# A change to a kernel

A Trainium2 kernel in Tile for eight cores. Each change is traced through the code before it is run; then its result is given, and at the end why.

## The reference

~~~python
import numpy as np
import jax
import jax.numpy as jnp
def _softmax(x, axis=-1):
    return jax.nn.softmax(x, axis=axis)
def _gelu(x):
    return jax.nn.gelu(x, approximate=True)
def _silu(x):
    return jax.nn.silu(x)
def _sigmoid(x):
    return jax.nn.sigmoid(x)
def _layernorm(x, axis=-1, eps=1e-05):
    m = jnp.mean(x, axis=axis, keepdims=True)
    v = jnp.var(x, axis=axis, keepdims=True)
    return (x - m) / jnp.sqrt(v + eps)
def _scatter_add(tgt, idx, src, axis=0):
    return tgt.at[idx].add(src)
def _segment_sum(src, seg, n):
    return jax.ops.segment_sum(src, seg, n)
kernel_name = 'mk_prb_d1_jaxref_r4_178328'
def setup_float32(seed: int=0):
    np.random.seed(seed)
    _w = jnp.asarray
    def _L0_attn_setup():
        import jax, jax.numpy as jnp
        import numpy as np
        B, T, C = (64, 64, 256)
        N_HEAD, HEAD_SIZE, KV_RANK = (16, 64, 128)
        BLOCK_SIZE = 64
        key = jax.random.key(0)
        ks = jax.random.split(key, 5)
        HD = N_HEAD * HEAD_SIZE
        def init(k, shape):
            fan_in = shape[0]
            bound = 1.0 / np.sqrt(fan_in)
            return jax.random.uniform(k, shape, jnp.float32, -bound, bound)
        return {'x': jax.random.normal(ks[0], (B, T, C), jnp.float32), 'w_kv_down': init(ks[1], (C, KV_RANK)), 'w_kv_up': init(ks[2], (KV_RANK, 2 * HD)), 'w_q': init(ks[3], (C, HD)), 'w_out': init(ks[4], (HD, C))}
    _L0_attn_in = _L0_attn_setup()
    def _L0_ffn_setup():
        import jax, jax.numpy as jnp
        import numpy as np
        H = 256
        I = 128
        E = 8
        K = 2
        SI = I * 2
        B, S = (2, 256)
        def _mlp(x, gw, uw, dw):
            return jax.nn.silu(x @ gw.T) * (x @ uw.T) @ dw.T
        key = jax.random.key(0)
        ks = jax.random.split(key, 9)
        s = 0.02
        return {'x': jax.random.normal(ks[0], (B, S, H), jnp.float32), 'gate_w': jax.random.normal(ks[1], (E, H), jnp.float32) * s, 'lb_bias': jnp.zeros((E,), jnp.float32), 'expert_gate_w': jax.random.normal(ks[2], (E, I, H), jnp.float32) * s, 'expert_up_w': jax.random.normal(ks[3], (E, I, H), jnp.float32) * s, 'expert_down_w': jax.random.normal(ks[4], (E, H, I), jnp.float32) * s, 'shared_gate_w': jax.random.normal(ks[5], (SI, H), jnp.float32) * s, 'shared_up_w': jax.random.normal(ks[6], (SI, H), jnp.float32) * s, 'shared_down_w': jax.random.normal(ks[7], (H, SI), jnp.float32) * s}
    _L0_ffn_in = _L0_ffn_setup()
    _d = {'L0_attn_x': _L0_attn_in['x'], 'L0_attn_w_kv_down': _L0_attn_in['w_kv_down'], 'L0_attn_w_kv_up': _L0_attn_in['w_kv_up'], 'L0_attn_w_q': _L0_attn_in['w_q'], 'L0_attn_w_out': _L0_attn_in['w_out'], 'L0_ffn_gate_w': _L0_ffn_in['gate_w'], 'L0_ffn_lb_bias': _L0_ffn_in['lb_bias'], 'L0_ffn_expert_gate_w': _L0_ffn_in['expert_gate_w'], 'L0_ffn_expert_up_w': _L0_ffn_in['expert_up_w'], 'L0_ffn_expert_down_w': _L0_ffn_in['expert_down_w'], 'L0_ffn_shared_gate_w': _L0_ffn_in['shared_gate_w'], 'L0_ffn_shared_up_w': _L0_ffn_in['shared_up_w'], 'L0_ffn_shared_down_w': _L0_ffn_in['shared_down_w']}
    _x0 = _d['L0_attn_x']
    _d['L0_attn_x'] = jax.random.normal(jax.random.fold_in(jax.random.key(0), 1), (8, 512, 256), dtype=_x0.dtype)
    del _x0
    return _d
def reference_float32(L0_attn_x, L0_attn_w_kv_down, L0_attn_w_kv_up, L0_attn_w_q, L0_attn_w_out, L0_ffn_gate_w, L0_ffn_lb_bias, L0_ffn_expert_gate_w, L0_ffn_expert_up_w, L0_ffn_expert_down_w, L0_ffn_shared_gate_w, L0_ffn_shared_up_w, L0_ffn_shared_down_w):
    def _L0_attn_ref(x, w_kv_down, w_kv_up, w_q, w_out):
        import jax, jax.numpy as jnp
        import numpy as np
        B, T, C = (64, 64, 256)
        N_HEAD, HEAD_SIZE, KV_RANK = (16, 64, 128)
        BLOCK_SIZE = 64
        Bx, Tx, Cx = x.shape
        HD = N_HEAD * HEAD_SIZE
        latent_kv = x @ w_kv_down
        kv = latent_kv @ w_kv_up
        k, v = (kv[..., :HD], kv[..., HD:])
        k = k.reshape(Bx, Tx, N_HEAD, HEAD_SIZE)
        v = v.reshape(Bx, Tx, N_HEAD, HEAD_SIZE)
        q = (x @ w_q).reshape(Bx, Tx, N_HEAD, HEAD_SIZE)
        scale = HEAD_SIZE ** (-0.5)
        att = jnp.einsum('bqhd,bkhd->bhqk', q, k) * scale
        causal = jnp.tril(jnp.ones((Tx, Tx), dtype=bool))
        att = jnp.where(causal, att, -jnp.inf)
        att = jax.nn.softmax(att, axis=-1)
        y = jnp.einsum('bhqk,bkhd->bqhd', att, v)
        y = y.reshape(Bx, Tx, HD)
        return y @ w_out
    def _L0_ffn_ref(x, gate_w, lb_bias, expert_gate_w, expert_up_w, expert_down_w, shared_gate_w, shared_up_w, shared_down_w):
        import jax, jax.numpy as jnp
        import numpy as np
        H = 256
        I = 128
        E = 8
        K = 2
        SI = I * 2
        B, S = (2, 256)
        def _mlp(x, gw, uw, dw):
            return jax.nn.silu(x @ gw.T) * (x @ uw.T) @ dw.T
        b, s, h = x.shape
        xf = x.reshape(-1, h)
        logits = xf @ gate_w.T + lb_bias
        scores = jax.nn.sigmoid(logits.astype(jnp.float32))
        topw, topi = jax.lax.top_k(scores, K)
        topw = (topw / (topw.sum(-1, keepdims=True) + 1e-08)).astype(x.dtype)
        out = jnp.zeros_like(xf)
        for e in range(E):
            m = topi == e
            sel = m.any(axis=-1)
            cnt = m.sum()
            wmean = (topw * m).sum() / jnp.maximum(cnt, 1).astype(topw.dtype)
            y = _mlp(xf, expert_gate_w[e], expert_up_w[e], expert_down_w[e])
            out = out + jnp.where(sel[:, None], y * wmean, jnp.zeros((), x.dtype))
        out = out.reshape(b, s, h)
        out = out + _mlp(x, shared_gate_w, shared_up_w, shared_down_w)
        return out
    x = L0_attn_x
    xn = _layernorm(x, axis=-1)
    x = x + _L0_attn_ref(xn, L0_attn_w_kv_down, L0_attn_w_kv_up, L0_attn_w_q, L0_attn_w_out) + _L0_ffn_ref(xn, L0_ffn_gate_w, L0_ffn_lb_bias, L0_ffn_expert_gate_w, L0_ffn_expert_up_w, L0_ffn_expert_down_w, L0_ffn_shared_gate_w, L0_ffn_shared_up_w, L0_ffn_shared_down_w)
    return x
_drawn_inputs = setup_float32
def setup_float32(seed=0):
    import zlib
    import numpy as np
    out = dict(_drawn_inputs(seed))
    spreads = {'L0_ffn_lb_bias': (0.0, 0.8)}
    factors = {'L0_attn_w_q': 32.606,
     'L0_ffn_gate_w': 7.838,
     'L0_ffn_expert_gate_w': 6.781,
     'L0_ffn_expert_up_w': 6.696,
     'L0_ffn_expert_down_w': 6.707,
     'L0_ffn_shared_gate_w': 3.38,
     'L0_ffn_shared_up_w': 3.345,
     'L0_ffn_shared_down_w': 3.349,
     'L0_attn_w_kv_down': 4.183,
     'L0_attn_w_kv_up': 3.732,
     'L0_attn_w_out': 3.748}
    for name, (base, spread) in spreads.items():
        noise = np.random.default_rng([zlib.crc32(name.encode()), seed]).standard_normal(out[name].shape)
        drawn = base * np.exp(spread * noise) if base else spread * noise
        out[name] = jnp.asarray(drawn.astype(out[name].dtype))
    for name, factor in factors.items():
        out[name] = (out[name] * factor).astype(out[name].dtype)
    return out
def setup_inputs():
    return {k: jnp.asarray(v).astype(jnp.bfloat16) for k, v in setup_float32(0).items()}
def reference(**inputs):
    out = reference_float32(**{k: v.astype(jnp.float32) for k, v in inputs.items()})
    return jax.tree.map(lambda v: v.astype(jnp.bfloat16), out)
~~~

## The kernel

This version passes the check below.

~~~python
import ml_dtypes
import numpy as np
import concourse.bass as bass
import concourse.tile as tile
from concourse import mybir
F32 = mybir.dt.float32
F16 = mybir.dt.float16
BF = mybir.dt.bfloat16
ALU = mybir.AluOpType
ACTF = mybir.ActivationFunctionType
AX = mybir.AxisListType
P = 128
NEG = -1.0e30
BIG = 60000.0
ORDER = (3, 1, 0, 2)
THIRDS = (0, 43, 86, 128)
ALL = [list(range(8))]
def _mask_factors():
    left = np.zeros((64, 2, 128), np.float32)
    right = np.zeros((64, 2, 64), np.float32)
    r = np.arange(64)
    right[:, :, :] = np.where(r[None, :] > r[:, None], NEG, 0.0)[:, None, :]
    left[r, 0, r] = 1.0
    left[r[:63], 1, 64 + r[:63]] = 1.0
    left[63, 1, 0:64] = 1.0
    right[63, 1, :] = NEG
    both = np.concatenate([left.reshape(64, -1), right.reshape(64, -1)], axis=1)
    return np.concatenate([both, both], axis=0).astype(ml_dtypes.bfloat16)
def _max_factors():
    left = np.zeros((64, 8, 3, 128), np.float16)
    for i in range(8):
        left[i, i] = 1.0
    for f in range(3):
        c0, c1 = THIRDS[f], THIRDS[f + 1]
        for k in range(c0 + 1, c1):
            left[8 + k - c0 - 1, :, f, k] = BIG
        left[8 + c1 - c0 - 1, :, f, c1:] = BIG
    return left.reshape(64, -1)
def _mask_columns():
    right = np.zeros((128, 2, 64), np.float16)
    for f in range(3):
        c0, c1 = THIRDS[f], THIRDS[f + 1]
        for q in range(c0, c1):
            for k in range(c0 + 1, c1):
                if k > q:
                    right[q, :, 8 + k - c0 - 1] = -BIG
            right[q, :, 8 + c1 - c0 - 1] = -BIG
    return right.reshape(128, 128)
def input_shard_spec():
    eight = ("core_a", "core_b", "hbm")
    return {
        "L0_attn_x": (eight, None, None),
        "L0_ffn_expert_gate_w": (eight, None, None),
        "L0_ffn_expert_up_w": (eight, None, None),
        "L0_ffn_expert_down_w": (eight, None, None),
        "L0_ffn_shared_gate_w": (eight, None),
        "L0_ffn_shared_up_w": (eight, None),
        "L0_ffn_shared_down_w": (eight, None),
    }
def kernel(tc: tile.TileContext, ins: dict, outs: list) -> None:
    with tc.manual_schedule(engines={mybir.EngineType.PE}):
        _body(tc, ins, outs)
def _body(tc, ins, outs):
    nc = tc.nc
    out = outs[0]
    x_d = ins["L0_attn_x"]
    with (
        tc.sbuf_pool(name="const", bufs=1) as cp,
        tc.sbuf_pool(name="work", bufs=2) as wp,
        tc.psum_pool(name="pu", bufs=4) as pu,
    ):
        x_sb = cp.tile([P, 4, 256], BF, name="x_sb")
        xr = x_d[0].rearrange("(t p) c -> p t c", p=P)
        wd = cp.tile([P, 2, 128], BF, name="wd")
        gw = cp.tile([8, 256], BF, name="gw")
        wgu = cp.tile([P, 2, 256], BF, name="wgu")
        wdn = cp.tile([P, 2, 128], BF, name="wdn")
        wsh = cp.tile([32, 3, 256], BF, name="wsh")
        wq = cp.tile([P, 2, 1024], BF, name="wq")
        wup = cp.tile([P, 2048], BF, name="wup")
        lb = cp.tile([P, 8], BF, name="lb")
        cst = cp.tile([P, 2 * 192], BF, name="cst")
        sm = cp.tile([P, 8, 3, P], F16, name="sm")
        wo = cp.tile([P, 8, 256], BF, name="wo")
        nc.vector.memset(lb[:], 0.0)
        nc.sync.dma_start(out=x_sb[:, 0:2], in_=xr[:, 0:2])
        nc.sync.dma_start(out=x_sb[:, 2:4], in_=xr[:, 2:4])
        for k, nm in enumerate(("gate", "up", "down")):
            nc.sync.dma_start(out=wsh[:, k], in_=ins[f"L0_ffn_shared_{nm}_w"][:, :])
        nc.sync.dma_start(out=wd[:], in_=ins["L0_attn_w_kv_down"].rearrange("(k p) r -> p k r", p=P))
        nc.gpsimd.dma_start(out=gw[:], in_=ins["L0_ffn_gate_w"][:, :])
        wqr = ins["L0_attn_w_q"].rearrange("(k p) r -> p k r", p=P)
        nc.sync.dma_start(out=wq[:, :, 0:512], in_=wqr[:, :, 0:512])
        nc.sync.dma_start(out=wup[:, 0:1024], in_=ins["L0_attn_w_kv_up"][:, 0:1024])
        nc.sync.dma_start(out=lb[0:1, :], in_=ins["L0_ffn_lb_bias"].rearrange("(o e) -> o e", o=1))
        nc.sync.dma_start(out=wup[:, 1024:2048], in_=ins["L0_attn_w_kv_up"][:, 1024:2048])
        nc.sync.dma_start(out=wq[:, :, 512:1024], in_=wqr[:, :, 512:1024])
        minus1 = cp.tile([P, 8], F32, name="minus1")
        nc.gpsimd.memset(minus1[:], -1.0)
        warm = cp.tile([P, 512], BF, name="warm")
        nc.vector.memset(warm[:], 0.0)
        idb = cp.tile([P, P], BF, name="idb")
        id16 = cp.tile([P, P], F16, name="id16")
        for t in (idb, id16):
            nc.gpsimd.memset(t[:], 0.0)
            nc.gpsimd.affine_select(out=t[:], in_=t[:], compare_op=ALU.not_equal, fill=1.0, base=0,
                                    pattern=[[-1, P]], channel_multiplier=1)
        m_l = cst[:, 0:256].rearrange("p (f c) -> p f c", f=2)
        m_r = cst[:, 256:384].rearrange("p (f c) -> p f c", f=2)
        eps = cp.tile([P, 1], F32, name="eps")
        nc.vector.memset(eps[:], 1e-5)
        sdum = cp.tile([P, 1], F32, name="sdum")
        nc.scalar.activation(out=sdum[:], in_=eps[:], func=ACTF.Sqrt)
        nc.scalar.dma_start(out=wgu[:, 0], in_=ins["L0_ffn_expert_gate_w"][0])
        nc.scalar.dma_start(out=wgu[:, 1], in_=ins["L0_ffn_expert_up_w"][0])
        nc.scalar.dma_start(out=wdn[:], in_=ins["L0_ffn_expert_down_w"][0].rearrange("(b h) i -> h b i", b=2))
        onesm = cp.tile([P, P], F16, name="onesm")
        nc.vector.memset(onesm[:], 1.0)
        mneg = []
        for k in range(4):
            mneg.append(cp.tile([P, P], F16, name=f"mneg{k}"))
        def warmup(n):
            pwm = pu.tile([P, 2, 512], F32, name="pwm", tag="u")
            for _ in range(n):
                nc.tensor.matmul(pwm[:, 0, :], warm[:, 0:P], warm[:], start=True, stop=True)
        warmup(8)
        warmup(1)
        gwT = cp.tile([P, 2, 8], BF, name="gwT")
        pg = pu.tile([P, 2, 8], BF, name="pg", tag="u")
        for c in range(2):
            nc.tensor.transpose(pg[:, c, :], gw[:, c * P:(c + 1) * P], idb[0:8, 0:8])
        nc.vector.tensor_copy(out=gwT[:], in_=pg[:])
        xnT = cp.tile([P, 2, 512], F16, name="xnT")
        mv = cp.tile([P, 4, 2], F32, name="mv")
        rstd = cp.tile([P, 4, 1], F32, name="rstd")
        xn = cp.tile([P, 4, 256], F16, name="xn")
        for hf in range(2):
            ts = slice(hf * 2, hf * 2 + 2)
            for t in (hf * 2, hf * 2 + 1):
                st = wp.tile([P, 6], F32, name="st", bufs=4)
                nc.vector.bn_stats(out=st[:], in_=x_sb[:, t, :])
                nc.vector.bn_aggr(out=mv[:, t, :], in_=st[:])
            std = wp.tile([P, 2, 1], F32, name="std")
            nc.scalar.activation(out=std[:], in_=mv[:, ts, 1:2], func=ACTF.Sqrt, bias=eps[:])
            nc.vector.reciprocal(out=rstd[:, ts], in_=std[:])
        for hf in range(2):
            pxt = pu.tile([P, 2, 256], F16, name="pxt", tag="u")
            for tt in range(2):
                t = hf * 2 + tt
                nc.vector.tensor_scalar(xn[:, t, :], x_sb[:, t, :], mv[:, t, 0:1], rstd[:, t, 0:1],
                                        ALU.subtract, ALU.mult)
                for c in range(2):
                    nc.tensor.transpose(pxt[:, c, tt * P:(tt + 1) * P], xn[:, t, c * P:(c + 1) * P], id16[:])
            if hf == 0:
                nc.scalar.copy(out=xnT[:, :, 0:256], in_=pxt[:])
            else:
                nc.vector.tensor_copy(out=xnT[:, :, 256:512], in_=pxt[:])
        nc.scalar.activation(out=sdum[:], in_=xnT[:, 0, 255:256], func=ACTF.Exp, scale=0.0)
        row0 = cp.tile([P, P], BF, name="row0")
        nc.vector.memset(row0[:], 0.0)
        nc.vector.memset(row0[0:1, :], 1.0)
        tri = cp.tile([P, 8, 8], F32, name="tri")
        nc.gpsimd.memset(tri[:], 0.0)
        nc.gpsimd.affine_select(out=tri[:], in_=tri[:], compare_op=ALU.is_ge, fill=1.0, base=0,
                                pattern=[[-1, 8], [1, 8]], channel_multiplier=0)
        selb = cp.tile([P, 4, 8], BF, name="selb")
        sel64 = cp.tile([P, 8, P], F16, name="sel64")
        nc.gpsimd.memset(sel64[:], 0.0)
        for b in (0, 64):
            v = sel64[b:b + 64]
            nc.gpsimd.affine_select(out=v, in_=v, compare_op=ALU.not_equal, fill=1.0, base=0,
                                    pattern=[[-1, 8], [0, P]], channel_multiplier=1)
        vaug = cp.tile([P, 4, 16, 65], F16, name="vaug")
        nc.vector.memset(vaug[:, :, :, 64:65], 1.0)
        wall = cp.tile([P, 8, 960], BF, name="wall")
        wshT = cp.tile([P, 4, 256], BF, name="wshT")
        def own_weights():
            pwt = pu.tile([P, 960], BF, name="pwt", tag="u")
            for k in range(2):
                for c in range(2):
                    o = k * 256 + c * P
                    nc.tensor.transpose(pwt[:, o:o + P], wgu[:, k, c * P:(c + 1) * P], idb[:])
            for b in range(2):
                nc.tensor.transpose(pwt[:, 512 + b * P:512 + (b + 1) * P], wdn[:, b, :], idb[:])
            for k in range(3):
                for c in range(2):
                    o = 768 + k * 64 + c * 32
                    nc.tensor.transpose(pwt[:, o:o + 32], wsh[:, k, c * P:(c + 1) * P], idb[0:32, 0:32])
            wown = cp.tile([P, 960], BF, name="wown")
            nc.vector.tensor_copy(out=wown[:], in_=pwt[:])
            with tc.collective(replica_groups=ALL, shared_outs=[wall[:]], sems=1) as cc:
                (rs,) = cc.sems
                inc = cc.remote_dma_broadcast_einops(wall[:], wown[:], remote_sem=rs, repeat="R p f -> S p R f")
                cc.wait_inc(rs, inc, acquire=[wall[:]])
            mcol = nc.inline_tensor(_mask_columns(), name="mask_columns")
            mxf = nc.inline_tensor(_max_factors(), name="max_factors")
            for first in (cst[0:1, 0:1], wo[0:1, 0, 0:1], sm[0:1, 0, 0, 0:1], sm[64:65, 0, 0, 0:1],
                          *(m[0:1, 0:1] for m in mneg)):
                nc.vector.tensor_copy(out=first, in_=wown[0:1, 0:1])
            nc.sync.dma_start(out=cst[:], in_=nc.inline_tensor(_mask_factors(), name="mask_factors")[:, :])
            for k in range(4):
                nc.sync.dma_start(out=mneg[k][:], in_=mcol[:, :])
            for b in (0, 64):
                nc.sync.dma_start(out=sm[b:b + 64].rearrange("p i f k -> p (i f k)"), in_=mxf[:, :])
            nc.sync.dma_start(out=wo[:], in_=ins["L0_attn_w_out"].rearrange("(k p) c -> p k c", p=P))
            for j in range(4):
                nc.gpsimd.tensor_copy(out=wshT[:, j].rearrange("p (r i) -> p r i", r=8),
                                      in_=wall[:, :, 768 + j * 32:768 + (j + 1) * 32])
        own_weights()
        latT = cp.tile([P, 512], F16, name="latT")
        pl = pu.tile([P, 512], F32, name="pl", tag="u")
        for c in range(2):
            nc.tensor.matmul(pl[:], wd[:, c, :], xnT[:, c, :], start=(c == 0), stop=(c == 1))
        nc.vector.tensor_copy(out=latT[:], in_=pl[:])
        qT = cp.tile([P, 8, 512], F16, name="qT")
        kT = cp.tile([P, 8, 512], F16, name="kT")
        def q_unit(i2):
            pq = pu.tile([P, 2, 512], F32, name="pq", tag="u")
            for j in range(2):
                i = i2 * 2 + j
                for c in range(2):
                    nc.tensor.matmul(pq[:, j, :], wq[:, c, i * P:(i + 1) * P], xnT[:, c, :],
                                     start=(c == 0), stop=(c == 1))
            nc.scalar.mul(out=qT[:, i2 * 2:i2 * 2 + 2, :], in_=pq[:], mul=0.125)
        def k_unit(i2):
            pk = pu.tile([P, 2, 512], F32, name="pk", tag="u")
            for j in range(2):
                i = i2 * 2 + j
                nc.tensor.matmul(pk[:, j, :], wup[:, i * P:(i + 1) * P], latT[:], start=True, stop=True)
            if i2 == 3:
                nc.scalar.copy(out=kT[:, i2 * 2:i2 * 2 + 2, :], in_=pk[:])
            else:
                nc.vector.tensor_copy(out=kT[:, i2 * 2:i2 * 2 + 2, :], in_=pk[:])
        def v_unit(t):
            pv = pu.tile([P, 16, 64], F32, name="pv", tag="u")
            for j in range(2):
                nc.tensor.matmul(pv[:, j * 8:(j + 1) * 8, :], latT[:, t * P:(t + 1) * P],
                                 wup[:, 1024 + j * 512:1024 + (j + 1) * 512], start=True, stop=True)
            if t >= 2:
                nc.vector.tensor_copy(out=vaug[:, t, :, 0:64], in_=pv[:])
            else:
                nc.scalar.copy(out=vaug[:, t, :, 0:64], in_=pv[:])
        sc = cp.tile([P, 4, 8], F32, name="sc")
        def logits():
            plg = pu.tile([P, 4, 8], F32, name="plg", tag="u")
            for t in range(4):
                for c in range(2):
                    nc.tensor.matmul(plg[:, t, :], xnT[:, c, t * P:(t + 1) * P], gwT[:, c, :],
                                     start=(t == 0 and c == 0), stop=False, skip_group_check=True)
                nc.tensor.matmul(plg[:, t, :], row0[:], lb[:], start=False, stop=True, skip_group_check=True)
            nc.scalar.activation(out=sc[:], in_=plg[:], func=ACTF.Exp, scale=-1.0)
        def router_a():
            nc.vector.tensor_scalar(sc[:], sc[:], 1.0, None, ALU.add)
            nc.vector.reciprocal(out=sc[:], in_=sc[:])
            sj = sc[:, :, None, :].to_broadcast([P, 4, 8, 8])
            si = sc[:, :, :, None].to_broadcast([P, 4, 8, 8])
            gt = cp.tile([P, 4, 8, 8], F32, name="gt")
            eq = cp.tile([P, 4, 8, 8], F32, name="eq")
            for t in range(4):
                nc.vector.tensor_tensor(eq[:, t], sj[:, t], si[:, t], ALU.is_equal)
                nc.gpsimd.tensor_tensor(eq[:, t], eq[:, t], tri[:], ALU.mult)
                nc.vector.tensor_tensor(gt[:, t], sj[:, t], si[:, t], ALU.is_gt)
            nc.vector.tensor_tensor(gt[:], gt[:], eq[:], ALU.add)
            rank = cp.tile([P, 4, 8], F32, name="rank")
            nc.vector.tensor_reduce(out=rank[:], in_=gt[:], axis=AX.X, op=ALU.add)
            stat = cp.tile([P, 4, 16], F16, name="stat")
            sel = stat[:, :, 8:16]
            nc.vector.tensor_scalar(sel, rank[:], 2.0, None, ALU.is_lt)
            nc.vector.tensor_copy(out=selb[:], in_=sel)
            ws = cp.tile([P, 4, 8], F32, name="ws")
            nc.vector.tensor_tensor(ws[:], sc[:], sel, ALU.mult)
            tsum = cp.tile([P, 4], F32, name="tsum")
            nc.vector.tensor_reduce(out=tsum[:], in_=ws[:], axis=AX.X, op=ALU.add)
            nc.vector.tensor_scalar(tsum[:], tsum[:], 1e-8, None, ALU.add)
            nc.vector.reciprocal(out=tsum[:], in_=tsum[:])
            nc.vector.tensor_tensor(stat[:, :, 0:8], ws[:], tsum[:, :, None].to_broadcast([P, 4, 8]), ALU.mult)
            return stat
        sall = cp.tile([P, 8, 16], F32, name="sall")
        msk = cp.tile([P, 8, 512], BF, name="msk")
        wm = cp.tile([P, 8], F32, name="wm")
        dws = cp.tile([P, 8, 256], BF, name="dws")
        def router_b(stat):
            pst = pu.tile([8, 512], BF, name="pst", tag="u")
            for t in range(4):
                nc.tensor.transpose(pst[:, t * P:(t + 1) * P], selb[:, t, :], idb[:])
            selT = cp.tile([8, 512], BF, name="selT")
            nc.vector.tensor_copy(out=selT[:], in_=pst[:])
            sel_d = nc.dram_tensor("sel_rows", (8, 512), BF, kind="Internal")
            nc.sync.dma_start(out=sel_d[:, :], in_=selT[:])
            nc.sync.dma_start(out=msk[:].rearrange("p e t -> p (e t)"),
                              in_=sel_d[:, :].rearrange("e t -> (e t)").partition_broadcast(P))
            psn = pu.tile([P, 16], F32, name="psn", tag="u")
            for t in range(4):
                nc.tensor.matmul(psn[:], onesm[:], stat[:, t, :], start=(t == 0), stop=(t == 3))
            smine = cp.tile([P, 16], F32, name="smine")
            nc.vector.tensor_copy(out=smine[:], in_=psn[:])
            with tc.collective(replica_groups=ALL, shared_outs=[sall[:]], sems=1) as cc:
                (rs,) = cc.sems
                inc = cc.remote_dma_broadcast_einops(sall[:], smine[:], remote_sem=rs, repeat="R p f -> S p R f")
                cc.wait_inc(rs, inc, acquire=[sall[:]])
        def wmean():
            half = sall[:]
            for n in (4, 2, 1):
                part = cp.tile([P, n, 16], F32, name=f"part{n}")
                nc.gpsimd.tensor_tensor(part[:], half[:, 0:n], half[:, n:2 * n], ALU.add)
                half = part[:]
            cnt = cp.tile([P, 8], F32, name="cnt")
            nc.gpsimd.tensor_scalar(cnt[:], half[:, 0, 8:16], 1.0, 1.0, ALU.max, ALU.mult)
            nc.gpsimd.tensor_tensor(cnt[:], cnt[:], minus1[:], ALU.pow)
            nc.gpsimd.tensor_tensor(wm[:], half[:, 0, 0:8], cnt[:], ALU.mult)
        hT = cp.tile([P, 10, 512], BF, name="hT")
        def ffn_w(e, k, c):
            if e < 8:
                return wall[:, e, k * 256 + c * P:k * 256 + (c + 1) * P]
            b = e - 8
            return wshT[:, k * 2 + c, b * P:(b + 1) * P]
        def ffn_unit(e):
            pf = pu.tile([P, 2, 512], F32, name="pf", tag="u")
            for c in range(2):
                nc.tensor.matmul(pf[:, 0, :], ffn_w(e, 0, c), xnT[:, c, :], start=(c == 0), stop=(c == 1))
            for c in range(2):
                nc.tensor.matmul(pf[:, 1, :], ffn_w(e, 1, c), xnT[:, c, :], start=(c == 0), stop=(c == 1))
            u = wp.tile([P, 512], BF, name="u", bufs=4)
            g = wp.tile([P, 512], BF, name="g", bufs=4)
            if e in ffn_order[-2:]:
                th = wp.tile([P, 512], F32, name="th", bufs=2)
                nc.scalar.activation(out=th[:], in_=pf[:, 0, :], func=ACTF.Tanh, scale=0.5)
                nc.scalar.mul(out=u[:], in_=pf[:, 1, :], mul=0.5)
                nc.vector.scalar_tensor_tensor(out=g[:], in0=th[:], scalar=1.0, in1=pf[:, 0, :],
                                               op0=ALU.add, op1=ALU.mult)
            else:
                nc.scalar.activation(out=g[:], in_=pf[:, 0, :], func=ACTF.Silu)
                nc.scalar.copy(out=u[:], in_=pf[:, 1, :])
                if e == ffn_order[-3]:
                    nc.scalar.activation(out=sdum[:], in_=u[:, 0:1], func=ACTF.Exp, scale=0.0)
            if e >= 8:
                nc.gpsimd.tensor_tensor(hT[:, e, :], g[:], u[:], ALU.mult)
            else:
                hr = wp.tile([P, 512], BF, name="hr", bufs=8)
                eng = nc.vector if e in ffn_order[6:8] else nc.gpsimd
                eng.tensor_tensor(hr[:], g[:], u[:], ALU.mult)
                hrs[e] = hr
        ffn_order = [0, 1, 8, 9, 2, 3, 4, 5, 6, 7]
        hrs = {}
        def mask_h(es):
            for e in es:
                nc.gpsimd.tensor_tensor(hT[:, e, :], hrs[e][:], msk[:, e, :], ALU.mult)
        def scale_down():
            for e in range(8):
                nc.gpsimd.tensor_scalar(dws[:, e, :], wall[:, e, 512:768], wm[:, e:e + 1], 1.0, ALU.mult, ALU.mult)
        iters = []
        for qb in ORDER:
            npu = (4, 2, 1, 1)[qb]
            per = 2 if qb >= 2 else 4
            for p0 in range(0, 8, per):
                iters.append((qb, p0, per, [(p, npu) for p in range(p0, p0 + per, npu)]))
        def s_unit(t, pr0, npu):
            qb = iters[t][0]
            N = (qb + 1) * P
            ps = pu.tile([P, 2, 512], F32, name="ps", tag="u")
            for j in range(npu):
                i = pr0 + j
                for par in range(2):
                    b = par * 64
                    nc.tensor.matmul(ps[:, par, j * N:(j + 1) * N], qT[b:b + 64, i, qb * P:(qb + 1) * P],
                                     kT[b:b + 64, i, 0:N], start=(j == 0), stop=False, skip_group_check=True)
            for j in range(npu):
                for f in range(2):
                    c0 = (j + 1) * N - P + f * 64
                    for par in range(2):
                        b = par * 64
                        nc.tensor.matmul(ps[:, par, c0:c0 + 64], m_l[b:b + 64, f, :], m_r[b:b + 64, f, :],
                                         start=False, stop=True, skip_group_check=True)
            nc.vector.tensor_reduce(
                out=mneg[t // 2 % 4][:].rearrange("p (a i) -> p a i", a=2)[:, :, pr0:pr0 + npu],
                in_=ps[:, :, 0:npu * N].rearrange("p a (j n) -> p a j n", j=npu),
                axis=AX.X, op=ALU.max, negate=True)
        mTs = {}
        yns = {}
        yTs = {}
        pts = {}
        def turn(a, b, k, eng=None):
            w0, w1 = (1 if a is None else 0), (3 if b is not None else 1)
            pp = pu.tile([P, 2, 512], F32, name="pp", tag="u")
            if w0 == w1:
                return pp, lambda: None
            ptr = pp[:, 0, :].rearrange("p (k q) -> p k q", q=P)
            if a is not None:
                nc.tensor.matmul(ptr[:, 0, :], mneg[a // 2 % 4][:], id16[:], start=True, stop=True)
            if b is not None:
                ynf = yns[b][k][:].rearrange("p h d -> p (h d)")
                for j in range(2):
                    nc.tensor.matmul(ptr[:, 1 + j, :], ynf[:, j * P:(j + 1) * P], id16[:], start=True, stop=True)
            def evacuate():
                both = wp.tile([P, 3, P], F16, name="both", bufs=14)
                if eng is None:
                    nc.scalar.copy(out=both[:, w0:w1], in_=ptr[:, w0:w1])
                else:
                    eng.tensor_copy(out=both[:, w0:w1], in_=ptr[:, w0:w1])
                if a is not None:
                    mTs[a] = mTs[a + 1] = both[:, 0]
                if b is not None:
                    qb, p0 = iters[b][:2]
                    for j in range(2):
                        yTs[qb, p0 + 2 * k + j] = both[:, 1 + j]
            return pp, evacuate
        def st_unit(t, pr0, npu):
            qb = iters[t][0]
            N = (qb + 1) * P
            mT = mTs[t]
            ps = pu.tile([P, 2, 512], F32, name="pst2", tag="u")
            for j in range(npu):
                i = pr0 + j
                if qb:
                    for par in range(2):
                        b = par * 64
                        nc.tensor.matmul(ps[:, par, j * N:j * N + qb * P].rearrange("p (k q) -> p k q", k=qb),
                                         sel64[b:b + 64, i, :],
                                         mT[b:b + 64, None, :].to_broadcast([64, qb, P]),
                                         start=(j == 0), stop=False, skip_group_check=True)
                for f in range(3):
                    c0, c1 = THIRDS[f], THIRDS[f + 1]
                    o = j * N + qb * P
                    for par in range(2):
                        b = par * 64
                        nc.tensor.matmul(ps[:, par, o + c0:o + c1], sm[b:b + 64, i, f, :], mT[b:b + 64, c0:c1],
                                         start=(qb == 0 and j == 0 and f == 0), stop=False, skip_group_check=True)
                for kb in range(qb + 1):
                    for par in range(2):
                        b = par * 64
                        nc.tensor.matmul(ps[:, par, j * N + kb * P:j * N + (kb + 1) * P],
                                         kT[b:b + 64, i, kb * P:(kb + 1) * P],
                                         qT[b:b + 64, i, qb * P:(qb + 1) * P],
                                         start=False, stop=True, skip_group_check=True)
            pt = wp.tile([P, 2, npu, N], F16, name=f"pt{qb}", bufs=6)
            nc.scalar.activation(out=pt[:], in_=ps[:, :, 0:npu * N].rearrange("p a (j n) -> p a j n", j=npu),
                                 func=ACTF.Exp)
            for j in range(npu):
                pts[qb, pr0 + j] = pt[:, :, j, :]
        def pv_group(t, k, pp):
            qb, p0 = iters[t][:2]
            n = qb + 1
            py = pp[:, 1, 0:260].rearrange("p (h d) -> p h d", h=4)
            first = True
            for hh in range(4):
                i = p0 + 2 * k + hh // 2
                for kb in range(n):
                    nc.tensor.matmul(py[:, hh, :], pts[qb, i][:, hh % 2, kb * P:(kb + 1) * P],
                                     vaug[:, kb, 2 * i + hh % 2, :],
                                     start=first, stop=(kb == n - 1), skip_group_check=True)
                    first = False
            def divide():
                rc = wp.tile([P, 4, 1], F32, name="rc")
                nc.vector.reciprocal(out=rc[:], in_=py[:, :, 64:65])
                yn = wp.tile([P, 4, 64], F16, name="yn", bufs=8)
                nc.vector.tensor_tensor(yn[:], py[:, :, 0:64], rc[:].to_broadcast([P, 4, 64]), ALU.mult)
                yns.setdefault(t, []).append(yn)
            return divide
        pos = {}
        def down(qb, es=range(10)):
            if 0 in es:
                pos[qb] = pu.tile([P, 256], F32, name="po", tag="u")
            po = pos[qb]
            for e in es:
                if e < 8:
                    dw = dws[:, e, :]
                    o = po[:]
                else:
                    dw = wall[:, :, 768 + 128 + (e - 8) * 32:768 + 128 + (e - 7) * 32]
                    o = po[:].rearrange("p (r h) -> p r h", r=8)
                nc.tensor.matmul(o, hT[:, e, qb * P:(qb + 1) * P], dw, start=(e == 0), stop=False)
            if qb == ORDER[-1] and 0 in es:
                nc.tensor.matmul(po[:], idb[:], x_sb[:, qb, :], start=False, stop=False)
        def project(qb, i):
            nc.tensor.matmul(pos[qb][:], yTs[qb, i], wo[:, i, :], start=False, stop=(i == 7))
        def store(qb):
            po = pos[qb]
            res = wp.tile([P, 256], BF, name="res", bufs=4)
            if qb == ORDER[-1]:
                nc.scalar.copy(out=res[:], in_=po[:])
            else:
                nc.vector.tensor_tensor(res[:], po[:], x_sb[:, qb, :], ALU.add)
            every = wp.tile([P, 8, 256], BF, name="every", bufs=4)
            cuts = [(0, 128)] if qb != ORDER[-1] else [(0, 64), (64, 128)]
            with tc.collective(replica_groups=ALL, shared_outs=[every[:]], sems=len(cuts)) as cc:
                incs = [cc.remote_dma_broadcast_einops(every[a:b], res[a:b], remote_sem=cc.sems[k],
                                                       repeat="R p f -> S p R f")
                        for k, (a, b) in enumerate(cuts)]
                for k, (a, b) in enumerate(cuts):
                    cc.wait_inc(cc.sems[k], incs[k], acquire=[every[a:b]])
            for k, (a, b) in enumerate(cuts):
                eng = (nc.sync, nc.scalar)[k]
                eng.dma_start(out=out[:, qb * P + a:qb * P + b, :].rearrange("r p c -> p r c"), in_=every[a:b])
        q_unit(0)
        logits()
        q_unit(1)
        k_unit(0)
        stat = router_a()
        v_unit(0)
        k_unit(1)
        q_unit(2)
        v_unit(1)
        k_unit(2)
        q_unit(3)
        v_unit(2)
        k_unit(3)
        v_unit(3)
        s_at = {0: 0, 2: 1, 5: 2, 8: 3}
        turn_at = {5: 0}
        turn_in = {0: 2, 2: 4, 4: 6, 6: 8, 7: 10}
        ffn_in = {0: 7}
        for r in range(10 - len(ffn_in)):
            if r in s_at:
                for pr0, npu in iters[s_at[r]][3]:
                    s_unit(s_at[r], pr0, npu)
            ffn_unit(ffn_order[r])
            if r == 3:
                router_b(stat)
            if r in turn_at:
                turn(turn_at[r], None, 0)[1]()
            if r == 4:
                wmean()
            if r == 6:
                scale_down()
        mask_h(e for e in range(8) if e not in ffn_in.values())
        last = len(iters)
        tail = last - 2
        s_plan = {0: (4,), 1: (5,), 2: (6, 7), 3: (8,), 4: (9,), 5: (10,), 6: (11,)}
        def narrow(t):
            a = [lambda p=p: st_unit(t, *p) for p in iters[t][3]]
            b = [lambda s=s, p=p: s_unit(s, *p) for s in s_plan.get(t, ()) for p in iters[s][3]]
            if t == 0:
                a, b = b, a
            while a or b:
                if a:
                    a.pop(0)()
                if b:
                    b.pop(0)()
        def closes(t):
            qb, p0, per = iters[t][:3]
            return qb if qb != ORDER[-1] and p0 + per == 8 else None
        def finish(t):
            qb = closes(t)
            if qb is not None:
                for i in range(8):
                    project(qb, i)
                store(qb)
        def wide(t):
            nxt = turn_in.get(t)
            prev = t - 3 if t >= 3 else None
            np_ = iters[prev][2] // 2 if prev is not None else 0
            nv = iters[t - 1][2] // 2 if t else 0
            if prev is not None and closes(prev) is not None:
                down(closes(prev))
            for k in range(max(np_, nv, 1)):
                pp, evacuate = turn(nxt if k == 0 else None, prev if k < np_ else None, k,
                                    nc.vector if t >= 8 else None)
                if k < nv:
                    divide = pv_group(t - 1, k, pp)
                evacuate()
                if k < nv:
                    divide()
            if t in ffn_in:
                ffn_unit(ffn_in[t])
                mask_h([ffn_in[t]])
            if prev is not None:
                finish(prev)
        def pv_only(t):
            for k in range(iters[t][2] // 2):
                pp = pu.tile([P, 2, 512], F32, name="pv", tag="u")
                pv_group(t, k, pp)()
        def turn_only(t, eng):
            for k in range(iters[t][2] // 2):
                turn(None, t, k, eng)[1]()
        for t in range(0, tail, 2):
            narrow(t)
            narrow(t + 1)
            wide(t)
            wide(t + 1)
        qb = ORDER[-1]
        if closes(tail - 3) is not None:
            down(closes(tail - 3))
        turn_only(tail - 3, None)
        finish(tail - 3)
        narrow(tail)
        narrow(tail + 1)
        pp, evacuate = turn(None, tail - 2, 0, nc.vector)
        divide = pv_group(tail - 1, 0, pp)
        evacuate()
        divide()
        down(qb, range(3))
        pv_only(tail)
        down(qb, range(3, 6))
        pv_only(tail + 1)
        down(qb, range(6, 8))
        def project_all(t):
            for i in range(iters[t][1], iters[t][1] + iters[t][2]):
                project(qb, i)
        turn_only(tail - 1, None)
        turn_only(tail, None)
        down(qb, range(8, 10))
        project_all(tail - 2)
        turn_only(tail + 1, None)
        project_all(tail - 1)
        project_all(tail)
        project_all(tail + 1)
        store(qb)
~~~

## The check

Each version is built for the chip and then run in the instruction-level simulator with its race detector on. The run must end, and the outputs must be finite and agree with the reference within bounds. A version can fail by a data race, a semaphore race, a deadlock, NaN or inf, wrong values, a read of memory that it has not written, or a refusal by the build. The simulator fills memory that was never written with NaN and refuses most reads of bytes that still belong to an earlier tile. Tile gives a tile its slot at its first write; tiles of one tag take their slots in the order in which the code first writes them, while other ready work may be reordered; a deadlock over slots is found when the kernel is built. The race detector takes semaphore waits and drains, with what follows from them, as order. Queue order serves between TensorE's matmuls and transposes, except in the row-tile case below; on another engine it does not order a compute instruction's write after an earlier compute instruction's read, whatever the distance. It also counts as data races, when nothing orders them, two engines on one PSUM bank and 32-partition quadrant, reads included; two matmuls from different row tiles of one tiling mode into one bank and quadrant; and two Pool instructions in which different Q7 cores both read or both write the same 16 partitions, the cores being counted from each operand's start partition. A wait on an engine's compute instruction covers its earlier compute instructions. Most reads of SBUF or PSUM bytes last written under another tensor's name are refused, padding included.

## Change 1, to the kernel above

~~~diff
--- before.py
+++ after.py
@@ -508,7 +508,7 @@
         s_at = {0: 0, 2: 1, 5: 2, 8: 3}
         turn_at = {5: 0}
         turn_in = {0: 2, 2: 4, 4: 6, 6: 8, 7: 10}
-        ffn_in = {0: 7}
+        ffn_in = {0: 6, 1: 7}
         for r in range(10 - len(ffn_in)):
             if r in s_at:
                 for pr0, npu in iters[s_at[r]][3]:
~~~

### Trace

1. The diff has one hunk. `ffn_in = {0: 7}` becomes `{0: 6, 1: 7}`. It alters `range(10 - len(ffn_in))` (9 trips become 8), the generator given to `mask_h`, and the `if t in ffn_in` branch of `wide`. Touched: tag "u" PSUM slots, `g`, `u`, `th`, `hr`, `hT[:, 6:8]`, and whatever hangs on the loop index r.

2. FFN coverage. `ffn_order = [0, 1, 8, 9, 2, 3, 4, 5, 6, 7]`, and r = 0..7 runs 0, 1, 8, 9, 2, 3, 4, 5. Experts 6 and 7 run in `wide(0)` and `wide(1)`. All ten units occur once.

3. Masking. `mask_h(e for e in range(8) if e not in ffn_in.values())` covers 0..5; `mask_h([6])` and `mask_h([7])` follow their own units. The first `down` is that of `closes(3)` in `wide(6)`, so all of `hT` is written by then.

4. Is a slot cycle created by the moved unit? In `wide(0)`, nv = 0, so `turn(2, None, 0)` is evacuated and then `pf` is allocated. In `wide(1)`, `turn(None, None, 0)` returns a bare pp, `pv_group(0, 0, pp)` writes it, `divide()` reads it, then `pf` is allocated. Every older "u" tile has its readers already written and they need no later PE instruction. No cycle over four slots is visible.

5. Rotating SBUF tiles. `hr` has bufs=8 and eight experts. Experts 6 and 7 still take the Tanh branch (`ffn_order[-2:]`), and the Exp preload stays on expert 5 at r = 7. `th` has two slots for two uses. Nothing is short.

6. Other work keyed by r: `router_b` at r = 3, `wmean` at 4, `turn_at` at 5, `scale_down` at 6; all are below 8. But `s_at = {0: 0, 2: 1, 5: 2, 8: 3}` has key 8, and r now stops at 7. Is `s_unit(3, ...)` issued anywhere else? `s_plan` lists 4, 5, 6, 7, 8, 9, 10, 11 only. It is not: iteration 3 never gets its row maximum.

7. What iteration 3 is: with ORDER (3, 1, 0, 2) and per = 2 for qb = 3, iters[3] = (3, 6, 2, [(6, 1), (7, 1)]). Its maxima should go to `mneg[3 // 2 % 4]` = mneg[1], columns 6, 7, 70 and 71. Iteration 2 fills columns 4, 5, 68 and 69 there.

8. Are the unfilled columns unwritten memory? `nc.sync.dma_start(out=mneg[k][:], in_=mcol[:, :])` writes the whole tile. `_mask_columns` sets only columns 8 and up of each half, so columns 6 and 7 hold 0. The read by `turn(2, ...)` is therefore of written bytes, and no refusal follows.

9. Use of the zeros. `mTs[a] = mTs[a + 1]` hands this transpose to iteration 3. `st_unit(3, 6, 1)` and `(3, 7, 1)` add the selected row, now 0, to the scores; the causal rows from 8 on still mask. Then Exp is applied with no maximum subtracted, into an F16 `pt`.

10. Is that harmless, softmax being shift invariant? It depends on score size. w_q has bound 32.606/16 = 2.04, deviation 1.18, so q has deviation 16 × 1.18 ≈ 18.8. The latent has 16 × 0.151 ≈ 2.4; w_kv_up has deviation about 0.19, so k has 11.3 × 2.4 × 0.19 ≈ 5.2. A score has 8 × 18.8 × 5.2 × 0.125 ≈ 98. With 385 to 512 keys per row, row maxima are around 250 or more.

11. exp(250) exceeds fp32, whose limit is near exp(88.7), and F16 ends at 65504, near exp(11.1). The Trainium skill gives +Inf for exp of +Inf and describes exp as overflowing far positive; `pt` thus receives inf. The PV matmul then sums inf times v and the ones column gives an inf denominator. `reciprocal` gives 0, and inf × 0 is NaN in `yn`. The transpose matmul and `project(3, 6)` and `project(3, 7)` carry it to rows 384..511 of the output.

12. Ordering around mneg[1]: the transpose waits on the DMA and on iteration 2's reduce, both tracked by Tile. Dropping two reduces adds no unordered pair.

13. Weighing: nothing in build, slots or ordering shows a fault. The lost `s_unit(3)` is certain on every schedule, and score magnitudes turn it into overflow rather than merely inexact values. The forecast is inf in `pt` of the last head pairs of block 3, then NaN in the output.

Verdict before the run: it produces NaN or inf (chance of passing: 3 in 100).

### Result

The version produced NaN or inf.

~~~text
concourse.bass_interp.WorkerFailure: Worker process crashed during simulation: 7 (exit code 1)
Worker 7 raised bass_rust.NonfiniteError: dt.float32@pst2_843_set:[[1024, 128], [1, 1024]]_acted has 20802 nonfinite elements, 15.87066650390625%
~~~

## Trying a fix

Steps 6 and 11 found it. The message's `pst2_843` carries the name of `st_unit`'s score tile, and [1, 1024] is its two 512-column halves; 20802 of 131072 elements is the stated 15.87%. The suffix `acted` likely marks the Exp result. `s_at` key 8 needs a reachable trip.

~~~diff
--- before.py
+++ after.py
@@ -506,5 +506,5 @@
         k_unit(3)
         v_unit(3)
-        s_at = {0: 0, 2: 1, 5: 2, 8: 3}
+        s_at = {0: 0, 2: 1, 5: 2, 7: 3}
         turn_at = {5: 0}
         turn_in = {0: 2, 2: 4, 4: 6, 6: 8, 7: 10}
~~~

Trip 7 issues `s_unit(3, 6, 1)` and `s_unit(3, 7, 1)`, so `mneg[1]` holds all its maxima before `wide(0)` transposes it, and the Exp inputs become bounded. FFN units 6 and 7 stay in `wide(0)` and `wide(1)`. Each added `ps` tile needs only its own reduce to free a "u" slot, so no slot cycle is expected. The remaining risk is a fault in the later phases that the early stop hid; it looks small. Chance of passing: 93 in 100.

The patched version passed the check.

The run confirms that the patched version, which was not run on a chip, builds, ends and agrees with the reference, with experts 6 and 7 still in `wide(0)` and `wide(1)`. The patch cures the fault. It gives up no part of the change; `s_unit(3, ...)` now stands ahead of `ffn_unit(5)`. Adding 3 to `s_plan`'s entry for 0 would also precede the transpose in `wide(0)`; that was not run.

## Why change 1 failed

The deciding rule is in the code: `if r in s_at` looks keys up only for the trips that run, so a key past the loop's end drops its work silently. Before the change the ninth trip, r = 8, reached key 8 and issued both `s_unit` calls of iteration 3. On a chip the same overflow follows from the code's arithmetic, and block 3's outputs would be spoiled (not run).

The trace in hindsight. Step 6 decided it, and steps 8 to 11 turned the omission into overflow instead of an unwritten read; step 10's deviation of 98 recounts to 97.96. The results settle step 10's question of whether missing shifts are harmless, which rested on an estimate of score size. The failing run stopped at a `pst2` tile, so the NaN that step 11 follows through `reciprocal` into the output rows was not observed. The patched version's pass bears out steps 2 to 5: running both units in `wide` left masking, slots and rotating tiles sound.

To carry over. When an edit shortens a loop whose trip count is derived from a table's length, compare every other table keyed by the loop index with the new last trip, since a key beyond it drops its work without an error.
